# Weight preparation in the prologue: forming the transposed difference b12 − b11 on the tensor engine with a negated identity

A Trainium2 kernel in raw Bass, reviewed for correctness before it was run.

## The reference

~~~python
import numpy as np
import jax
import jax.numpy as jnp
def _softmax(x, axis=-1):
    return jax.nn.softmax(x, axis=axis)
def _gelu(x):
    return jax.nn.gelu(x, approximate=True)
def _silu(x):
    return jax.nn.silu(x)
def _sigmoid(x):
    return jax.nn.sigmoid(x)
def _layernorm(x, axis=-1, eps=1e-05):
    m = jnp.mean(x, axis=axis, keepdims=True)
    v = jnp.var(x, axis=axis, keepdims=True)
    return (x - m) / jnp.sqrt(v + eps)
def _scatter_add(tgt, idx, src, axis=0):
    return tgt.at[idx].add(src)
def _segment_sum(src, seg, n):
    return jax.ops.segment_sum(src, seg, n)
kernel_name = 'mk_adaln_ffn_d1_seqx_r4_cbbf86'
def setup_inputs(seed: int=0):
    np.random.seed(seed)
    _w = jnp.asarray
    def _rec_inputs():
        import jax
        import jax.numpy as jnp
        _rk = jax.random.key(seed)
        x = -7.109e-05 + 0.9999 * jax.random.normal(jax.random.fold_in(_rk, 1), (64, 64, 1024), jnp.float32)
        _lenS = 64 - jax.random.randint(jax.random.fold_in(_rk, 7), (64,), 0, max(1, 64 // 4) + 1, jnp.int32)
        _lenS2 = 64 - jax.random.randint(jax.random.fold_in(_rk, 8), (64,), 0, max(1, 64 // 4) + 1, jnp.int32)
        itok_B_0_15 = jax.random.randint(jax.random.fold_in(_rk, 11), (64,), 0, 16, jnp.int32)
        return (x, itok_B_0_15)
    x, itok_B_0_15 = _rec_inputs()
    def _L0_cond_setup():
        import jax, jax.numpy as jnp
        import numpy as np
        B, C, T = (64, 64, 1024)
        S, D = (16, 64)
        key = jax.random.key(seed)
        k1, k2, k3 = jax.random.split(key, 3)
        x = jax.random.normal(k1, (B, C, T), dtype=jnp.float32)
        condition = jax.random.randint(k2, (B,), 0, S, dtype=jnp.int64)
        bound = float(np.sqrt(6.0 / C))
        weights = jax.random.uniform(k3, (S, C, D), dtype=jnp.float32, minval=-bound, maxval=bound)
        return {'x': x, 'condition': condition, 'weights': weights}
    _L0_cond_all = _L0_cond_setup()
    _L0_cond_in = {k: v for k, v in _L0_cond_all.items() if k in ('weights',)}
    del _L0_cond_all
    def _L0_ffn_setup():
        import jax, jax.numpy as jnp
        import numpy as np
        NUM_EXPERTS = 4
        HIDDEN = 1024
        RANK = 8
        ALPHA = 8.0
        SCALE = ALPHA / RANK
        key = jax.random.key(seed)
        ks = jax.random.split(key, 6)
        B, T, H, E, R = (4, 1024, HIDDEN, NUM_EXPERTS, RANK)
        x = jax.random.normal(ks[0], (B, T, H), dtype=jnp.float32)
        W_up = jax.random.normal(ks[1], (H, H), dtype=jnp.float32) / np.sqrt(H)
        gate_w = jax.random.normal(ks[2], (E, H), dtype=jnp.float32) / np.sqrt(H)
        expert_bias = jnp.zeros((E,), dtype=jnp.float32)
        lora_A = jax.random.normal(ks[3], (E, R, H), dtype=jnp.float32) / np.sqrt(H)
        lora_B = jax.random.normal(ks[4], (E, H, R), dtype=jnp.float32) * 0.01
        return {'x': x, 'W_up': W_up, 'gate_w': gate_w, 'expert_bias': expert_bias, 'lora_A': lora_A, 'lora_B': lora_B}
    _L0_ffn_all = _L0_ffn_setup()
    _L0_ffn_in = {k: v for k, v in _L0_ffn_all.items() if k in ('W_up', 'gate_w', 'expert_bias', 'lora_A', 'lora_B')}
    del _L0_ffn_all
    return {'x': x, 'itok_B_0_15': itok_B_0_15, 'L0_cond_weights': _L0_cond_in['weights'], 'L0_ffn_W_up': _L0_ffn_in['W_up'], 'L0_ffn_gate_w': _L0_ffn_in['gate_w'], 'L0_ffn_expert_bias': _L0_ffn_in['expert_bias'], 'L0_ffn_lora_A': _L0_ffn_in['lora_A'], 'L0_ffn_lora_B': _L0_ffn_in['lora_B']}
def reference(x, itok_B_0_15, L0_cond_weights, L0_ffn_W_up, L0_ffn_gate_w, L0_ffn_expert_bias, L0_ffn_lora_A, L0_ffn_lora_B):
    import jax
    import jax.numpy as jnp
    def _L0_cond_ref(x, condition, weights):
        import jax, jax.numpy as jnp
        import numpy as np
        B, C, T = (64, 64, 1024)
        S, D = (16, 64)
        W = weights[condition]
        return jnp.einsum('bct,bcd->bdt', x, W)
    def _L0_ffn_ref(x, W_up, gate_w, expert_bias, lora_A, lora_B):
        import jax, jax.numpy as jnp
        import numpy as np
        NUM_EXPERTS = 4
        HIDDEN = 1024
        RANK = 8
        ALPHA = 8.0
        SCALE = ALPHA / RANK
        B, T, H = x.shape
        E = gate_w.shape[0]
        x_flat = x.reshape(-1, H)
        logits = x_flat @ gate_w.T + expert_bias
        top1 = jnp.argmax(logits, axis=-1)
        one_hot = jax.nn.one_hot(top1, E, dtype=x_flat.dtype)
        base_out = jnp.einsum('bth,oh->bto', x, W_up)
        z = jnp.einsum('nh,erh->ner', x_flat, lora_A)
        d = jnp.einsum('ner,ehr->neh', z, lora_B) * SCALE
        delta = jnp.einsum('neh,ne->nh', d, one_hot)
        return base_out + delta.reshape(B, T, H)
    x = x + _L0_ffn_ref(_L0_cond_ref(x, itok_B_0_15, L0_cond_weights), L0_ffn_W_up, L0_ffn_gate_w, L0_ffn_expert_bias, L0_ffn_lora_A, L0_ffn_lora_B)
    return x
_drawn_inputs = setup_inputs
def setup_inputs(seed=0):
    import zlib
    import numpy as np
    out = dict(_drawn_inputs(seed))
    spreads = {'L0_ffn_expert_bias': (0.0, 0.1)}
    factors = {}
    for name, (base, spread) in spreads.items():
        noise = np.random.default_rng([zlib.crc32(name.encode()), seed]).standard_normal(out[name].shape)
        drawn = base * np.exp(spread * noise) if base else spread * noise
        out[name] = jnp.asarray(drawn.astype(out[name].dtype))
    for name, factor in factors.items():
        out[name] = (out[name] * factor).astype(out[name].dtype)
    return out
~~~

## The kernel before

This version passed the check below.

Parts that the change does not touch are left out, as marked.

~~~python
import concourse.bass as bass
from concourse import mybir
from contextlib import ExitStack
def adaln_ffn_kernel(
    nc: bass.Bass,
    x: bass.AP,
    cond_index: bass.AP,
    cond_weights: bass.AP,
    w_up: bass.AP,
    gate_w: bass.AP,
    expert_bias: bass.AP,
    lora_a: bass.AP,
    lora_b: bass.AP,
    out: bass.AP,
):
    fp32 = mybir.dt.float32
    fp32r = mybir.dt.float32r
    i32 = mybir.dt.int32
    ALU = mybir.AluOpType
    ACT = mybir.ActivationFunctionType
    AX = mybir.AxisListType
    B, C, T = x.shape
    S, _, D = cond_weights.shape
    O, _ = w_up.shape
    E, R, _ = lora_a.shape
    P = 128
    KC = T // P
    OC = O // P
    KH = KC // 2
    OH = OC // 2
    HALF = T // 2
    ER = E * R
    GC = E + ER
    BANK = 512
    QUARTER = BANK // 2
    STRIP = 32
    BLOCKS = B // 4
    WARM_UP = 62
    ROUTE_STEPS = 7
# ... lines 40 to 42 left out
    OPS = ["a11", "a12", "a22", "s1", "s2", "s4", "s3"]
    ROUTED = ["a11", "a12", "s2", "s3"]
    WIDE = BANK + GC
    ctx = ExitStack()
    with ctx:
        def sb(name, shape, dt):
            return ctx.enter_context(nc.sbuf_tensor(name, shape, dt))
        def banks(name, n):
            return ctx.enter_context(nc.psum_tensor(name, [P, n, BANK], fp32))
        def sem(name):
            return ctx.enter_context(nc.semaphore(name))
# ... lines 54 to 57 left out
        w_raw = raw.enter_context(nc.sbuf_tensor("w_raw", [P, OH, T], fp32))
# ... lines 59 to 81 left out
        t_sb = early.enter_context(nc.sbuf_tensor("t_sb", [P, OH, BANK], fp32))
        b12_sb = early.enter_context(nc.sbuf_tensor("b12_sb", [P, OH, BANK], fp32))
        lora_b4 = early.enter_context(nc.sbuf_tensor("lora_b4", [P, OC, 4, ER], fp32))
        lora_b_sb = early.enter_context(nc.sbuf_tensor("lora_b_sb", [P, E, OC, R], fp32))
        router_sb = early.enter_context(nc.sbuf_tensor("router_sb", [GC, T], fp32))
        early.close()
        sb("gap_q", [P, 32], fp32)
        w_q = {n: sb(f"w_q{n}", [P, 2, 2, QUARTER], fp32r) for n in (5, 6, 7)}
        middle = ExitStack()
        rebuilt_b22 = middle.enter_context(nc.sbuf_tensor("rebuilt_b22", [P, 2, 2, 2, QUARTER], fp32))
        middle.close()
        hl_q = {n: sb(f"hl_q{n}", [P, 2, 2, P], fp32r) for n in (5, 6, 3, 7)}
        a22_even = sb("a22_even", [P, BANK], fp32)
        q_sum = {n: sb(f"q_sum{n}", [P, QUARTER], fp32) for n in (5, 6)}
        sb("gap_end", [P, 224], fp32)
        a11 = sb("a11", [P, BANK], fp32)
        a12 = sb("a12", [P, BANK], fp32)
        a21 = sb("a21", [P, BANK], fp32)
        a22 = sb("a22", [P, BANK], fp32)
        s1_sum = sb("s1_sum", [P, BANK], fp32)
        s2_sum = sb("s2_sum", [P, BANK], fp32)
        gate_diff = sb("gate_diff", [P, KH, GC], fp32)
        bias_sb = sb("bias_sb", [P, GC], fp32)
        partial = sb("partial", [P, GC], fp32)
        bank_x = banks("bank_x", 2)
        bank_y = banks("bank_y", 2)
        bank_b = banks("bank_b", 1)
        bank_c = banks("bank_c", 1)
        y_ps = banks("y_ps", 2)
        chains = [bank_x, bank_y]
        ident_zero = sem("ident_zero")
        ident_done = sem("ident_done")
        zeros_done = sem("zeros_done")
        const_done = sem("const_done")
        bias_zero = sem("bias_zero")
        pair_zero = sem("pair_zero")
        pair_loaded = [sem(f"pair_loaded{s}") for s in range(4)]
        index_loaded = sem("index_loaded")
        router_loaded = sem("router_loaded")
        bias_loaded = sem("bias_loaded")
        lora_b_loaded = sem("lora_b_loaded")
        lora_b_copied = sem("lora_b_copied")
        w_up_loaded = [sem(f"w_up_loaded{c}") for c in range(OC)]
        x_loaded = [sem(f"x_loaded{s}") for s in range(4)]
        stored = [sem(f"stored{t}") for t in range(2)]
        piece_stage = {b: [sem(f"{b}_{c}_stage") for c in range(OH)] for b in ("b11", "b21", "b12", "b22")}
        t_stage = {k: [sem(f"t{k}_{c}_stage") for c in range(OH)] for k in (1, 2, 3, 4)}
        gate_stage = sem("gate_stage")
        gate_diff_high = sem("gate_diff_high")
# ... lines 131 to 170 left out
        PAIRS = BLOCKS // 2 - 1
        LAST = BLOCKS - 1
# ... lines 173 to 180 left out
        SUM_AT = {5: 1, 6: 2, 3: 3, 7: 4}
        QUARTER_AT = {2: 1, 1: 2, 5: 3, 3: 4, 6: 5, 7: 6, 4: 7}
        FINE_AT = {5: 1, 7: 2, 6: 3, 4: 4}
# ... lines 184 to 191 left out
        TURNED, HIGH, LOW = 1, 2, 3
        FORMED = 1
        WEIGHT_OF = {"b11": "a11", "b21": "a12", "b22": "s4", 1: "s1", 2: "s2", 3: "s3", 4: "a22"}
        BANK_OF = {("b21", 0): (bank_b, 0), ("b11", 0): (bank_y, 0), ("b12", 0): (y_ps, 1),
# ... lines 196 to 200 left out
        LAST_TURNED = ("b21", 3)
        FIRST_Y = [(0, 1), (0, 0), (1, 0), (1, 1), (2, 0), (3, 0), (3, 1), (2, 1)]
        FIRST_Y_BANK = [(y_ps, 0), (y_ps, 0), (bank_x, 0), (y_ps, 0), (bank_c, 0), (bank_b, 0), (bank_c, 0), (bank_b, 0)]
        Y_AT = {name: n + 1 for n, name in enumerate(FIRST_Y)}
        def bank_of(name):
            bank, n = BANK_OF[name]
            return bank[:, n, :]
# ... lines 208 to 210 left out
        def by_k(ap):
            return ap.rearrange("q (k n) -> q k n", n=P)
        def t_place(k, c):
            return {1: t_sb[:, c, :], 2: b12_sb[:, c, :], 3: bank_of(("b11", c)), 4: bank_of(("b21", c))}[k]
        def strips(ap, j):
            return ap.rearrange("q (c j n) -> q j c n", j=4, n=STRIP)[:, j, :, :]
        def raw_slot(row):
            return row // OH * 2 + row % 2
        def low_sum(eng, k, c):
            eng.wait_ge(t_stage[k][c], HIGH)
            eng.tensor_tensor(turn_target(WEIGHT_OF[k], c, 1), by_k(t_place(k, c)),
                              turn_target(WEIGHT_OF[k], c, 0).bitcast(fp32), ALU.subtract).then_inc(t_stage[k][c], 1)
        def columns(ap, n):
            return ap[:, n * QUARTER:(n + 1) * QUARTER]
        def two(ap):
            return ap.rearrange("q (k n) -> q k n", k=2)
        QUARTER_SUM = {5: q_sum[5][:, :], 6: q_sum[6][:, :], 3: columns(a22_even, 1), 7: columns(a22_even, 0)}
        REBUILT = {(k, n): rebuilt_b22[:, k, n, :, :] for k in range(2) for n in range(2)}
        FINE_SUM = {5: REBUILT[0, 0], 7: REBUILT[0, 1], 6: REBUILT[1, 1], 4: REBUILT[1, 0]}
# ... lines 230 to 258 left out
        def _(sp):
            def load_pair(q, par, t):
                for b in range(2):
                    rows = slice(b * C, (b + 1) * C)
                    index = sp.value_load(index_sb[0:1, bass.ds(4 * q + 2 * t + b, 1)], min_val=0, max_val=S - 1)
                    sp.dma_start(cond_pair[rows, 2 * par + t, b * D:(b + 1) * D],
                                 cond_weights[bass.ds(index, 1), :, :].rearrange("s c d -> (s c) d"))\
                       .then_inc(pair_loaded[2 * par + t], 16)
            def load_first_pair(q, t):
                sp.wait_ge(index_loaded, 16)
                sp.wait_ge(pair_zero, 1)
                load_pair(q, q, t)
            def load_next_pair(q, par, t):
                sp.wait_ge(y_done, 4 * q + 2 * t - 6)
                load_pair(q, par, t)
            def load_w_up(row):
                c = row % OH
                if c >= 2:
                    for b in ("b11", "b21") if row < OH else ("b12", "b22"):
                        sp.wait_ge(piece_stage[b][c - 2], TURNED)
                sp.dma_start(w_raw[:, raw_slot(row), :], w_up[row * P:(row + 1) * P, :]).then_inc(w_up_loaded[row], 16)
            load_w_up(0)
            load_w_up(4)
            load_w_up(1)
            sp.dma_start(x_sb[:, 0, :], x_pairs[0]).then_inc(x_loaded[0], 16)
            load_first_pair(0, 0)
            load_w_up(5)
            load_w_up(2)
            load_w_up(6)
            load_first_pair(0, 1)
            sp.dma_start(x_sb[:, 1, :], x_pairs[1]).then_inc(x_loaded[1], 16)
# ... lines 290 to 302 left out
            def store_quarter(q, par, n):
                cols = slice(BANK + n * QUARTER, BANK + (n + 1) * QUARTER)
                sp.dma_start(out_pairs[2 * q, :, cols], x_sb[:, 2 * par, cols]).then_inc(stored[0], 16)
            def store_first_tile(q, par):
                sp.wait_ge(c11_out, q + 1)
# ... lines 308 to 349 left out
            load_next_pair(3, 1, 1)
            store_first_tile(1, 1)
            store_second_tile(1, 1)
            in_pairs(sp, even, odd)
            sp.wait_ge(stored[0], 32 * BLOCKS + 16)
            sp.wait_ge(stored[1], 32 * BLOCKS)
        @block.gpsimd
        def _(pool):
            pool.memset(ident[:, :], 0.0).then_inc(ident_zero, 1)
            pool.wait_ge(ident_zero, 1)
            pool.affine_select(out=ident[:, :], in_=ident[:, :], compare_op=ALU.not_equal, fill=1.0,
                               base=0, pattern=[[-1, P]], channel_multiplier=1).then_inc(ident_done, 1)
            pool.memset(bias_sb[:, :], 0.0).then_inc(bias_zero, 1)
            pool.memset(cond_pair[:, :, :], 0.0).then_inc(pair_zero, 1)
            for e in range(E):
                pool.memset(rank_w[:, e:e + 1], float(E - e)).then_inc(const_done, 1)
            def spread_lora():
                pool.wait_ge(lora_b_copied, 1)
                pool.tensor_copy(lora_b4[:, :, 1, :], lora_b4[:, :, 0, :])
                pool.tensor_tensor(lora_b4[:, :, 2, :].rearrange("p j (e r) -> p j e r", e=E),
                                   lora_b_sb[:, :, :, :].rearrange("p e j r -> p j e r"),
                                   lora_b4[:, :, 0, :].rearrange("p j (e r) -> p j e r", e=E), ALU.subtract)\
                    .then_inc(lora_b_copied, 1)
                pool.wait_ge(lora_b_copied, 2)
                pool.tensor_copy(lora_b4[:, :, 3, :], lora_b4[:, :, 2, :]).then_inc(lora_b_copied, 1)
# ... lines 375 to 402 left out
            def one(q):
                pool.wait_ge(low["s1"], q)
                for c in range(OH):
                    pool.wait_ge(t_stage[1][c], LOW)
                add_s1(pool, q)
                pool.wait_ge(low["s2"], q)
# ... lines 409 to 440 left out
        def _(act):
# ... lines 442 to 447 left out
            def move_first_y(t, h, to):
                act.wait_ge(y_done, Y_AT[t, h])
                act.activation(to[:, :], first_y_bank(t, h), ACT.Copy).then_inc(y_summed, 1)
            def round_operand(op, src, q, used):
                if used:
# ... lines 453 to 468 left out
                act.wait_ge(s2_added, q + 1)
                round_operand("s2", s2_sum, q, used)
            def round_s4(q, used):
                act.wait_ge(s4_added, q + 1)
                round_operand("s4", a12, q, used)
            def round_s3(q, used):
                act.wait_ge(s3_added, q + 1)
                round_operand("s3", a21, q, used)
            def round_piece(b, c):
                act.wait_ge(piece_stage[b][c], TURNED)
                act.activation(turn_target(WEIGHT_OF[b], c, 0), by_k(bank_of((b, c))), ACT.Copy)\
                   .then_inc(piece_stage[b][c], 1)
            def copy_b12(c):
                act.wait_ge(piece_stage["b12"][c], TURNED)
                act.activation(b12_sb[:, c, :], bank_of(("b12", c)), ACT.Copy).then_inc(piece_stage["b12"][c], 1)
            def round_sum(k, c):
                act.wait_ge(t_stage[k][c], FORMED)
                act.activation(turn_target(WEIGHT_OF[k], c, 0), by_k(t_place(k, c)), ACT.Copy).then_inc(t_stage[k][c], 1)
            def round_gate():
                halves = bank_of("gate")[:, 0:KC * GC].rearrange("q (h k c) -> q h k c", h=2, c=GC)
                act.wait_ge(gate_stage, TURNED)
                act.activation(gate_diff[:, :, :], halves[:, 0], ACT.Copy)
                act.activation(gate_target("a11", 0), halves[:, 0], ACT.Copy)
                act.activation(gate_target("a12", 0), halves[:, 1], ACT.Copy)
                act.activation(gate_target("s2", 0), halves[:, 1], ACT.Copy).then_inc(gate_stage, 1)
            def round_lora():
                act.wait_ge(lora_b_loaded, 16)
                act.activation(lora_b4[:, :, 0, :].rearrange("p j (e r) -> p j e r", e=E).bitcast(fp32r),
                               lora_b_sb[:, :, :, :].rearrange("p e j r -> p j e r"), ACT.Copy).then_inc(lora_b_copied, 1)
            def copy_lora(h):
                act.wait_ge(lora_stage[h], TURNED)
                act.activation(lora_columns(lora_b_hl[:, :], h), bank_of(f"lora{h}").rearrange("q (j p) -> q j p", p=P),
                               ACT.Copy).then_inc(lora_stage[h], 1)
            def round_gate_difference():
                act.wait_ge(gate_stage, LOW)
                act.activation(gate_target("s3", 0), gate_diff[:, :, :], ACT.Copy).then_inc(gate_diff_high, 1)
            def move_first_z(src):
                act.wait_ge(z_turned, 1)
                act.activation(z_t[0][:, :], src, ACT.Copy).then_inc(z_ready, 1)
            def wait_all_turned():
                b, c = LAST_TURNED
                act.wait_ge(piece_stage[b][c], TURNED)
            def move_z(q, par, t, bank):
                act.wait_ge(z_turned, 2 * q + t + 1)
                if not (isinstance(q, int) and q == 0):
                    act.wait_ge(delta22 if t else delta12, q)
                act.activation(z_t[t][:, :], bank[:, 0:P], ACT.Copy).then_inc(z_ready, 1)
            act.wait_ge(ident_done, 1)
            act.activation(z_t[0][:, :], ident[:, :], ACT.Copy)
            round_piece("b21", 0)
            round_piece("b11", 0)
            copy_b12(0)
            round_piece("b22", 0)
            round_gate()
            round_piece("b11", 1)
            round_piece("b21", 1)
            round_sum(2, 0)
            move_first_y(0, 1, a12)
            act.wait_ge(y_summed, Y_AT[0, 1])
            round_operand("a12", a12, 0, False)
            copy_b12(1)
            round_piece("b22", 1)
            move_first_y(0, 0, a11)
            round_gate_difference()
            round_sum(3, 0)
            act.wait_ge(y_summed, Y_AT[0, 0])
            round_operand("a11", a11, 0, False)
            copy_b12(2)
            round_sum(2, 1)
            round_piece("b11", 2)
            move_first_y(1, 0, a21)
            round_sum(3, 1)
            move_first_y(1, 1, a22)
            round_sum(4, 1)
            round_piece("b22", 2)
            round_lora()
            round_piece("b11", 3)
            copy_b12(3)
            round_sum(2, 2)
            round_sum(4, 0)
            round_piece("b22", 3)
            copy_lora(0)
            round_s2(0, False)
            copy_lora(1)
            round_sum(3, 3)
            round_sum(2, 3)
            round_piece("b21", 2)
            act.wait_ge(low["a11"], 1)
            act.wait_ge(s2_added, 1)
            act.wait_ge(s3_added, 1)
            move_first_y(2, 0, a11)
            round_sum(1, 1)
            round_sum(3, 2)
            round_piece("b21", 3)
            wait_all_turned()
            round_s3(0, False)
            round_s1(0, False)
            round_s4(0, False)
            round_sum(1, 3)
            round_sum(4, 2)
# ... lines 569 to 589 left out
            def round_even_a22(q, g):
# ... lines 591 to 593 left out
                else:
                    act.wait_ge(quarter_done, quarters(g - 1, 4))
                act.activation(hl["a22"][:, 0, :, :], by_k(a22_even[:, :]), ACT.Copy).then_inc(high["a22"], 1)
            def round_odd_a22(q, g):
                act.wait_ge(quarter_done, quarters(g, 2))
                act.activation(hl["a22"][:, 0, 2:4, :], two(columns(a22, 1)), ACT.Copy).then_inc(odd_high, 1)
            def round_quarter(n, g):
                act.wait_ge(quarter_sum, sums(g, n))
                act.activation(hl_q[n][:, 0, :, :], two(QUARTER_SUM[n]), ACT.Copy).then_inc(quarter_high, 1)
            def round_fine(n):
                act.wait_ge(fine_sum, FINE_AT[n])
                act.activation(fine_weight(n, 0), FINE_SUM[n], ACT.Copy).then_inc(fine_high, 1)
            def one(q):
                load_x(q + 1, 0, 0)
# ... lines 608 to 658 left out
        def _(pe):
# ... lines 660 to 663 left out
            def make_y(q, par, t):
                for d in range(2):
                    for j in range(4):
                        for b in range(2):
                            rows = slice(b * C, (b + 1) * C)
                            at = b * D + d * STRIP
                            mm = pe.matmul(y_ps[j * STRIP:(j + 1) * STRIP, b, d * QUARTER:(d + 1) * QUARTER],
                                           cond_pair[rows, 2 * par + t, at:at + STRIP],
                                           strips(x_sb[rows, 2 * par + t, :], j),
                                           start=True, stop=True, tile_position=(b * C, j * STRIP))
                mm.then_inc(y_done, 2)
            def make_first_y(t, h):
                pe.wait_ge(x_loaded[t], 16)
                pe.wait_ge(pair_loaded[t], 32)
                for k in range(KH):
                    mm = pe.matmul(first_y_bank(t, h)[:, k * P:(k + 1) * P],
                                   x_sb[:, t, (h * KH + k) * P:(h * KH + k + 1) * P], cond_pair[:, t, :],
                                   start=True, stop=True)
                mm.then_inc(y_done, 1)
            def turn(b, c):
                row, half = {"b11": (c, 0), "b21": (c, 1), "b12": (OH + c, 0), "b22": (OH + c, 1)}[b]
                pe.wait_ge(w_up_loaded[row], 16)
                for k in range(KH):
                    mm = pe.transpose(bank_of((b, c))[:, k * P:(k + 1) * P],
                                      w_raw[:, raw_slot(row), half * HALF + k * P:half * HALF + (k + 1) * P], ident[:, :])
                mm.then_inc(piece_stage[b][c], 1)
            def turn_gate():
                pe.wait_ge(router_loaded, 32)
                for k in range(KC):
                    mm = pe.transpose(bank_of("gate")[:, k * GC:(k + 1) * GC], router_sb[:, k * P:(k + 1) * P],
                                      ident[0:GC, 0:GC])
                mm.then_inc(gate_stage, 1)
            def turn_lora(h):
                pe.wait_ge(lora_b_copied, 3)
                for j in range(OH):
                    mm = pe.transpose(bank_of(f"lora{h}")[:, j * P:(j + 1) * P],
                                      lora_b4[:, h * OH + j, :, :].rearrange("p n q -> p (n q)"), ident[:, :])
                mm.then_inc(lora_stage[h], 1)
            def wait_piece_read(b, c):
                if b == "b11":
                    pe.wait_ge(t_stage[3][c], LOW)
                elif b == "b21":
                    pe.wait_ge(t_stage[4][c], LOW)
                elif b == "b22":
                    pe.wait_ge(piece_stage[b][c], LOW)
                    pe.wait_ge(t_stage[2][c], FORMED)
                else:
                    pe.wait_ge(piece_stage[b][c], HIGH)
            def wait_y_moved(t, h):
                pe.wait_ge(y_summed, Y_AT[t, h])
            def wait_pieces(b, half):
                for c in (2 * half, 2 * half + 1):
                    pe.wait_ge(piece_stage[b][c], LOW)
            def wait_sums(k, half):
                for c in (2 * half, 2 * half + 1):
                    pe.wait_ge(t_stage[k][c], LOW)
            def multiply_half(op, n, bank, fresh):
                pe.wait_ge(low[op], 1)
                cols = slice(QUARTER + GC, WIDE) if n else slice(0, QUARTER + GC)
                dst = bank[:, n, 0:QUARTER] if n else bank[:, 0, 0:QUARTER + GC]
                for k in range(KH):
                    for a, b in ((0, 0), (0, 1), (1, 0)):
                        mm = pe.matmul(dst, hl[op][:, a, k, :], w_of[op][:, b, k, cols],
                                       start=(fresh and k == 0 and a + b == 0),
                                       stop=(k == KH - 1 and a == 1), skip_group_check=not fresh)
                if n:
                    mm.then_inc(product_done[op], 1)
            def multiply(op, q, bank, fresh, ahead_of_last=None):
                pe.wait_ge(low[op], q + 1)
# ... lines 733 to 741 left out
                for k in range(KH):
                    for a, b in ((0, 0), (0, 1), (1, 0)):
                        if ahead_of_last and k == KH - 1 and a == 1:
                            ahead_of_last()
                        for dst, cols in pieces:
                            mm = pe.matmul(dst, hl[op][:, a, k, :], w[:, b, k, cols],
                                           start=(fresh and k == 0 and a + b == 0),
                                           stop=(k == KH - 1 and a == 1), skip_group_check=not fresh)
                mm.then_inc(product_done[op], 1)
            def add_delta(t, dst, src):
                return pe.matmul(dst, z_t[t][:, :], src, start=False, stop=True, skip_group_check=True)
            def add_delta_pair(t, bank):
                for n in range(2):
                    mm = add_delta(t, bank[:, n, 0:QUARTER], lora_b_hl[:, n * QUARTER:(n + 1) * QUARTER])
                return mm
            def turn_z(dst, q, t):
                pe.wait_ge(route_step, ROUTE_STEPS * (2 * q + t + 1))
                pe.transpose(dst, z_parts[:, :, :].rearrange("p n q -> p (n q)"), ident[:, :]).then_inc(z_turned, 1)
            def delta11_of(q, pair):
                pe.wait_ge(z_ready, 2 * q + 1)
# ... lines 762 to 780 left out
            def third_product(q, pair):
                pe.wait_ge(low["s4"], q + 1)
                for k in range(KH):
                    if k == KH - 1:
                        turn_second_z(q, pair)
                    for a, b in ((0, 0), (0, 1), (1, 0)):
                        mm = pe.matmul(bank_c[:, 0, :], hl["s4"][:, a, k, :], w_of["s4"][:, b, k, 0:BANK],
                                       start=(k == 0 and a + b == 0), stop=(k == KH - 1 and a == 1))
                mm.then_inc(product_done["s4"], 1)
                delta12_of(q)
            def warm_up(n, bank):
                for _ in range(n):
                    pe.matmul(bank[:, 0:P], zeros[:, :], zeros[:, :], start=True, stop=True)
            pe.wait_ge(zeros_done, 1)
            warm_up(8, bank_x[:, 1, :])
            pe.wait_ge(ident_done, 1)
            turn("b21", 0)
            turn("b11", 0)
            warm_up(2, bank_x[:, 1, :])
            turn("b12", 0)
            turn("b22", 0)
            turn_gate()
            wait_piece_read("b12", 0)
            turn("b11", 1)
            turn("b21", 1)
            make_first_y(0, 1)
            pe.wait_ge(gate_stage, LOW)
            turn("b12", 1)
            wait_piece_read("b22", 0)
            turn("b22", 1)
            wait_y_moved(0, 1)
            make_first_y(0, 0)
            wait_piece_read("b12", 1)
            turn("b11", 2)
            wait_y_moved(0, 0)
            turn("b12", 2)
            turn("b22", 2)
            wait_piece_read("b22", 1)
            make_first_y(1, 0)
            wait_piece_read("b12", 2)
            make_first_y(1, 1)
            wait_piece_read("b11", 0)
            wait_pieces("b21", 0)
            pe.wait_ge(gate_stage, LOW)
            multiply_half("a12", 0, bank_y, True)
            wait_y_moved(1, 1)
            turn("b11", 3)
            wait_piece_read("b11", 1)
            turn("b12", 3)
            wait_y_moved(1, 0)
            wait_pieces("b11", 0)
            pe.wait_ge(gate_stage, LOW)
            multiply_half("a11", 0, bank_x, True)
            wait_piece_read("b12", 3)
            turn("b22", 3)
            wait_piece_read("b22", 2)
            turn_lora(0)
            wait_piece_read("b21", 1)
            wait_pieces("b11", 1)
            multiply_half("a11", 1, bank_x, True)
            wait_piece_read("b21", 0)
            turn_lora(1)
            pe.wait_ge(lora_stage[0], HIGH)
            make_first_y(2, 0)
            wait_piece_read("b22", 3)
            turn("b21", 2)
            pe.wait_ge(lora_stage[1], HIGH)
            make_first_y(3, 0)
            wait_sums(2, 0)
# ... lines 850 to 857 left out
            wait_piece_read("b11", 2)
            wait_pieces("b21", 1)
            multiply_half("a12", 1, bank_y, True)
            wait_sums(3, 0)
# ... lines 862 to 867 left out
            multiply_half("s3", 1, bank_x, False)
            wait_piece_read("b21", 2)
            turn_z(y_ps[:, 1, 0:P], 0, 0)
            wait_y_moved(3, 1)
            wait_pieces("b22", 0)
            wait_pieces("b22", 1)
            multiply("s4", 0, bank_c, True)
            delta11_of(0, bank_y)
# ... lines 876 to 888 left out
            def one(q):
# ... lines 890 to 896 left out
                pe.wait_ge(p1_out, q + 1)
                multiply("s2", q, chain, False, lambda: wait_y_inputs(q + 1, 0, 0))
                make_y(q + 1, 0, 0)
                pe.wait_ge(p4_out, q)
# ... lines 901 to 904 left out
                pe.wait_ge(u2_out, q + 1)
                multiply("s3", q, chain, False, lambda: wait_y_inputs(q + 1, 0, 1))
                make_y(q + 1, 0, 1)
                third_product(q, pair)
                pe.wait_ge(u3_out, q + 1)
                second_delta(q, chain)
            def even(q, g):
# ... lines 912 to 916 left out
                pe.wait_ge(p1_out, q + 1)
                multiply("s2", q, chain, False, lambda: wait_y_inputs(q + 1, 1, 0))
                make_y(q + 1, 1, 0)
                pe.wait_ge(c12_out, q)
# ... lines 921 to 924 left out
                pe.wait_ge(u2_out, q + 1)
                multiply("s3", q, chain, False, lambda: wait_y_inputs(q + 1, 1, 1))
                make_y(q + 1, 1, 1)
                third_product(q, pair)
                pe.wait_ge(u3_out, q + 1)
                second_delta(q, chain)
            def quarter(bank, fresh, left, right):
                for k in range(2):
                    for a, b in ((0, 0), (0, 1), (1, 0)):
                        mm = pe.matmul(bank[:, 0, 0:QUARTER], left[:, a, k, :], right[:, b, k, :],
                                       start=(fresh and k == 0 and a + b == 0), stop=(k == 1 and a == 1),
                                       skip_group_check=not fresh)
                mm.then_inc(quarter_done, 1)
            def q1(g):
                quarter(bank_c, True, hl["a22"][:, :, 0:2, :], w_of["a22"][:, :, 0:2, 0:QUARTER])
# ... lines 940 to 995 left out
            def last_columns(n):
# ... lines 997 to 1001 left out
                pe.wait_ge(z_ready, 2 * LAST + 1)
                add_delta(0, dst, lora_b_hl[:, BANK + n * QUARTER:BANK + (n + 1) * QUARTER]).then_inc(delta12, 1)
            def close(q, g, chain, pair):
                pe.wait_ge(y_summed, 4 * q + 4)
# ... lines 1006 to 1011 left out
                pe.wait_ge(quarter_out, quarters(g, 6))
                q_of_sum(7, g, bank_c, False)
                pe.wait_ge(quarter_out, quarters(g, 3))
                multiply("s1", q, bank_b, True)
# ... lines 1016 to 1019 left out
                second_delta(q, chain)
                last_columns(1)
            one(1)
            in_pairs(pe, even, odd)
        @block.vector
        def _(dve):
            def low_piece(b, c):
                dve.wait_ge(piece_stage[b][c], HIGH)
                dve.tensor_tensor(turn_target(WEIGHT_OF[b], c, 1), by_k(bank_of((b, c))),
                                  turn_target(WEIGHT_OF[b], c, 0).bitcast(fp32), ALU.subtract)\
                   .then_inc(piece_stage[b][c], 1)
            def form_sum(k, c):
                if k == 1:
                    dve.wait_ge(piece_stage["b12"][c], HIGH)
                    dve.wait_ge(piece_stage["b11"][c], HIGH)
                    a, b = b12_sb[:, c, :], bank_of(("b11", c))
                elif k == 2:
                    dve.wait_ge(t_stage[1][c], FORMED)
                    dve.wait_ge(piece_stage["b22"][c], HIGH)
                    a, b = bank_of(("b22", c)), t_place(1, c)
                elif k == 3:
                    dve.wait_ge(t_stage[2][c], FORMED)
                    dve.wait_ge(piece_stage["b11"][c], LOW)
                    a, b = t_place(2, c), bank_of(("b11", c))
                else:
                    dve.wait_ge(t_stage[2][c], FORMED)
                    dve.wait_ge(piece_stage["b21"][c], LOW)
                    a, b = bank_of(("b21", c)), t_place(2, c)
                dve.tensor_tensor(t_place(k, c), a, b, ALU.subtract).then_inc(t_stage[k][c], 1)
            def low_gate():
                halves = bank_of("gate")[:, 0:KC * GC].rearrange("q (h k c) -> q h k c", h=2, c=GC)
                dve.wait_ge(gate_stage, HIGH)
                for to, half in (("a11", 0), ("a12", 1), ("s2", 1)):
                    dve.tensor_tensor(gate_target(to, 1), halves[:, half], gate_target(to, 0).bitcast(fp32),
# ... lines 1054 to 1139 left out
                dve.wait_ge(p5_out, q + 1)
                add_bank(bank_c, par, 0, 1).then_inc(c12_out, 1)
            def after_delta21(q, par):
                dve.wait_ge(delta21, q + 1)
                add_pair(chains[par], par, 1, 0).then_inc(c21_out, 1)
            def after_delta22(q, par):
                dve.wait_ge(delta22, q + 1)
                dve.wait_ge(u3_out, q + 1)
                add_bank(bank_b, par, 1, 1).then_inc(c22_out, 1)
            dve.memset(zeros[:, :], 0.0).then_inc(zeros_done, 1)
            low_piece("b21", 0)
            low_piece("b11", 0)
            form_sum(1, 0)
            low_piece("b22", 0)
            form_sum(2, 0)
            low_gate()
            form_sum(3, 0)
            low_piece("b11", 1)
            low_piece("b21", 1)
            form_sum(1, 1)
            low_piece("b22", 1)
            form_sum(2, 1)
            form_sum(4, 0)
            form_sum(3, 1)
            low_sum(dve, 3, 0)
            form_sum(4, 1)
            form_sum(1, 2)
            low_sum(dve, 3, 1)
            low_piece("b11", 2)
            low_sum(dve, 4, 1)
            form_sum(2, 2)
            low_piece("b22", 2)
            low_piece("b11", 3)
            form_sum(1, 3)
            low_sum(dve, 4, 0)
            form_sum(2, 3)
            low_piece("b22", 3)
            form_sum(3, 3)
            dve.wait_ge(bias_loaded, 16)
            dve.wait_ge(const_done, E)
            after_p1(0, 0)
            form_sum(3, 2)
            low_sum(dve, 3, 3)
            low_sum(dve, 2, 2)
            low_piece("b21", 2)
            low_sum(dve, 3, 2)
            low_gate_difference()
            low_piece("b21", 3)
            form_sum(4, 2)
            after_p6(0, 0)
            form_sum(4, 3)
            low_sum(dve, 4, 2)
            score_p2(0, 0)
# ... lines 1193 to 1226 left out
            def one(q):
# ... lines 1228 to 1236 left out
                turn_y(q + 1, 0, 1, a12)
                dve.wait_ge(lora_stage[1], HIGH)
                dve.wait_ge(t_stage[1][0], LOW)
                dve.wait_ge(t_stage[1][2], LOW)
                rebuild(0, 0)
                rebuild(0, 1)
# ... lines 1243 to 1296 left out
            def drain(n, g, bank, tile, half, after):
# ... lines 1298 to 1300 left out
                cols = columns(x_sb[:, tile, :], half)
                dve.tensor_tensor(cols, bank[:, 0, 0:QUARTER], cols, ALU.add).then_inc(quarter_out, 1)
            def odd(q, g, closing):
                low_quarter(5, g)
# ... lines 1305 to 1371 left out
_INS = ['x', 'itok_B_0_15', 'L0_cond_weights', 'L0_ffn_W_up', 'L0_ffn_gate_w', 'L0_ffn_expert_bias',
        'L0_ffn_lora_A', 'L0_ffn_lora_B']
def kernel(**inputs):
# ... lines 1375 to 1380 left out
    for name in _INS:
        a = _np.ascontiguousarray(inputs[name])
        arrays[f"in_{name}_dram"] = a
        args.append(nc.dram_tensor(f"in_{name}_dram", a.shape, _mybir.dt.from_np(a.dtype), kind="ExternalInput").ap())
    args.append(nc.dram_tensor("out_dram", inputs['x'].shape, _mybir.dt.float32, kind="ExternalOutput").ap())
# ... lines 1386 to 1389 left out
~~~

## The change

The prologue needs t1 = b12ᵀ − b11ᵀ for each of the four row chunks. Earlier it transposed b12, copied it to SBUF on the scalar engine and subtracted b11 on the vector engine. This version accumulates both transposes in one PSUM bank with two matmuls per 128 columns, one against `ident` and one against a new `neg_ident`, and the scalar engine copies the finished difference into `t_sb`. That removes four full-width vector subtractions, and the SBUF total is unchanged because `neg_ident` is taken out of `gap_end`.

~~~diff
--- before.py
+++ after.py
@@ -92,9 +92,10 @@
         middle.close()
         hl_q = {n: sb(f"hl_q{n}", [P, 2, 2, P], fp32r) for n in (5, 6, 3, 7)}
         a22_even = sb("a22_even", [P, BANK], fp32)
         q_sum = {n: sb(f"q_sum{n}", [P, QUARTER], fp32) for n in (5, 6)}
-        sb("gap_end", [P, 224], fp32)
+        neg_ident = sb("neg_ident", [P, P], fp32)
+        sb("gap_end", [P, 224 - P], fp32)
         a11 = sb("a11", [P, BANK], fp32)
         a12 = sb("a12", [P, BANK], fp32)
         a21 = sb("a21", [P, BANK], fp32)
         a22 = sb("a22", [P, BANK], fp32)
@@ -110,8 +111,10 @@
         y_ps = banks("y_ps", 2)
         chains = [bank_x, bank_y]
         ident_zero = sem("ident_zero")
         ident_done = sem("ident_done")
+        neg_zero = sem("neg_zero")
+        neg_done = sem("neg_done")
         zeros_done = sem("zeros_done")
         const_done = sem("const_done")
         bias_zero = sem("bias_zero")
         pair_zero = sem("pair_zero")
@@ -273,9 +276,9 @@
                 load_pair(q, par, t)
             def load_w_up(row):
                 c = row % OH
                 if c >= 2:
-                    for b in ("b11", "b21") if row < OH else ("b12", "b22"):
+                    for b in ("b21", "b12") if row < OH else ("b12", "b22"):
                         sp.wait_ge(piece_stage[b][c - 2], TURNED)
                 sp.dma_start(w_raw[:, raw_slot(row), :], w_up[row * P:(row + 1) * P, :]).then_inc(w_up_loaded[row], 16)
             load_w_up(0)
             load_w_up(4)
@@ -358,8 +361,12 @@
             pool.memset(ident[:, :], 0.0).then_inc(ident_zero, 1)
             pool.wait_ge(ident_zero, 1)
             pool.affine_select(out=ident[:, :], in_=ident[:, :], compare_op=ALU.not_equal, fill=1.0,
                                base=0, pattern=[[-1, P]], channel_multiplier=1).then_inc(ident_done, 1)
+            pool.memset(neg_ident[:, :], 0.0).then_inc(neg_zero, 1)
+            pool.wait_ge(neg_zero, 1)
+            pool.affine_select(out=neg_ident[:, :], in_=neg_ident[:, :], compare_op=ALU.not_equal, fill=-1.0,
+                               base=0, pattern=[[-1, P]], channel_multiplier=1).then_inc(neg_done, 1)
             pool.memset(bias_sb[:, :], 0.0).then_inc(bias_zero, 1)
             pool.memset(cond_pair[:, :, :], 0.0).then_inc(pair_zero, 1)
             for e in range(E):
                 pool.memset(rank_w[:, e:e + 1], float(E - e)).then_inc(const_done, 1)
@@ -477,11 +484,11 @@
             def round_piece(b, c):
                 act.wait_ge(piece_stage[b][c], TURNED)
                 act.activation(turn_target(WEIGHT_OF[b], c, 0), by_k(bank_of((b, c))), ACT.Copy)\
                    .then_inc(piece_stage[b][c], 1)
-            def copy_b12(c):
+            def copy_t1(c):
                 act.wait_ge(piece_stage["b12"][c], TURNED)
-                act.activation(b12_sb[:, c, :], bank_of(("b12", c)), ACT.Copy).then_inc(piece_stage["b12"][c], 1)
+                act.activation(t_place(1, c), bank_of(("b12", c)), ACT.Copy).then_inc(t_stage[1][c], 1)
             def round_sum(k, c):
                 act.wait_ge(t_stage[k][c], FORMED)
                 act.activation(turn_target(WEIGHT_OF[k], c, 0), by_k(t_place(k, c)), ACT.Copy).then_inc(t_stage[k][c], 1)
             def round_gate():
@@ -516,25 +523,25 @@
             act.wait_ge(ident_done, 1)
             act.activation(z_t[0][:, :], ident[:, :], ACT.Copy)
             round_piece("b21", 0)
             round_piece("b11", 0)
-            copy_b12(0)
+            copy_t1(0)
             round_piece("b22", 0)
             round_gate()
             round_piece("b11", 1)
             round_piece("b21", 1)
             round_sum(2, 0)
             move_first_y(0, 1, a12)
             act.wait_ge(y_summed, Y_AT[0, 1])
             round_operand("a12", a12, 0, False)
-            copy_b12(1)
+            copy_t1(1)
             round_piece("b22", 1)
             move_first_y(0, 0, a11)
             round_gate_difference()
             round_sum(3, 0)
             act.wait_ge(y_summed, Y_AT[0, 0])
             round_operand("a11", a11, 0, False)
-            copy_b12(2)
+            copy_t1(2)
             round_sum(2, 1)
             round_piece("b11", 2)
             move_first_y(1, 0, a21)
             round_sum(3, 1)
@@ -542,9 +549,9 @@
             round_sum(4, 1)
             round_piece("b22", 2)
             round_lora()
             round_piece("b11", 3)
-            copy_b12(3)
+            copy_t1(3)
             round_sum(2, 2)
             round_sum(4, 0)
             round_piece("b22", 3)
             copy_lora(0)
@@ -686,8 +693,18 @@
                 for k in range(KH):
                     mm = pe.transpose(bank_of((b, c))[:, k * P:(k + 1) * P],
                                       w_raw[:, raw_slot(row), half * HALF + k * P:half * HALF + (k + 1) * P], ident[:, :])
                 mm.then_inc(piece_stage[b][c], 1)
+            def form_t1(c):
+                pe.wait_ge(w_up_loaded[c], 16)
+                pe.wait_ge(w_up_loaded[OH + c], 16)
+                pe.wait_ge(neg_done, 1)
+                for k in range(KH):
+                    dst = bank_of(("b12", c))[:, k * P:(k + 1) * P]
+                    cols = slice(k * P, (k + 1) * P)
+                    pe.matmul(dst, w_raw[:, raw_slot(OH + c), cols], ident[:, :], start=True, stop=False)
+                    mm = pe.matmul(dst, w_raw[:, raw_slot(c), cols], neg_ident[:, :], start=False, stop=True)
+                mm.then_inc(piece_stage["b12"][c], 1)
             def turn_gate():
                 pe.wait_ge(router_loaded, 32)
                 for k in range(KC):
                     mm = pe.transpose(bank_of("gate")[:, k * GC:(k + 1) * GC], router_sb[:, k * P:(k + 1) * P],
@@ -707,9 +724,9 @@
                 elif b == "b22":
                     pe.wait_ge(piece_stage[b][c], LOW)
                     pe.wait_ge(t_stage[2][c], FORMED)
                 else:
-                    pe.wait_ge(piece_stage[b][c], HIGH)
+                    pe.wait_ge(t_stage[1][c], FORMED)
             def wait_y_moved(t, h):
                 pe.wait_ge(y_summed, Y_AT[t, h])
             def wait_pieces(b, half):
                 for c in (2 * half, 2 * half + 1):
@@ -796,25 +813,25 @@
             pe.wait_ge(ident_done, 1)
             turn("b21", 0)
             turn("b11", 0)
             warm_up(2, bank_x[:, 1, :])
-            turn("b12", 0)
+            form_t1(0)
             turn("b22", 0)
             turn_gate()
             wait_piece_read("b12", 0)
             turn("b11", 1)
             turn("b21", 1)
             make_first_y(0, 1)
             pe.wait_ge(gate_stage, LOW)
-            turn("b12", 1)
+            form_t1(1)
             wait_piece_read("b22", 0)
             turn("b22", 1)
             wait_y_moved(0, 1)
             make_first_y(0, 0)
             wait_piece_read("b12", 1)
             turn("b11", 2)
             wait_y_moved(0, 0)
-            turn("b12", 2)
+            form_t1(2)
             turn("b22", 2)
             wait_piece_read("b22", 1)
             make_first_y(1, 0)
             wait_piece_read("b12", 2)
@@ -825,9 +842,9 @@
             multiply_half("a12", 0, bank_y, True)
             wait_y_moved(1, 1)
             turn("b11", 3)
             wait_piece_read("b11", 1)
-            turn("b12", 3)
+            form_t1(3)
             wait_y_moved(1, 0)
             wait_pieces("b11", 0)
             pe.wait_ge(gate_stage, LOW)
             multiply_half("a11", 0, bank_x, True)
@@ -1028,13 +1045,9 @@
                 dve.tensor_tensor(turn_target(WEIGHT_OF[b], c, 1), by_k(bank_of((b, c))),
                                   turn_target(WEIGHT_OF[b], c, 0).bitcast(fp32), ALU.subtract)\
                    .then_inc(piece_stage[b][c], 1)
             def form_sum(k, c):
-                if k == 1:
-                    dve.wait_ge(piece_stage["b12"][c], HIGH)
-                    dve.wait_ge(piece_stage["b11"][c], HIGH)
-                    a, b = b12_sb[:, c, :], bank_of(("b11", c))
-                elif k == 2:
+                if k == 2:
                     dve.wait_ge(t_stage[1][c], FORMED)
                     dve.wait_ge(piece_stage["b22"][c], HIGH)
                     a, b = bank_of(("b22", c)), t_place(1, c)
                 elif k == 3:
@@ -1148,30 +1161,26 @@
                 add_bank(bank_b, par, 1, 1).then_inc(c22_out, 1)
             dve.memset(zeros[:, :], 0.0).then_inc(zeros_done, 1)
             low_piece("b21", 0)
             low_piece("b11", 0)
-            form_sum(1, 0)
             low_piece("b22", 0)
             form_sum(2, 0)
             low_gate()
             form_sum(3, 0)
             low_piece("b11", 1)
             low_piece("b21", 1)
-            form_sum(1, 1)
             low_piece("b22", 1)
             form_sum(2, 1)
             form_sum(4, 0)
             form_sum(3, 1)
             low_sum(dve, 3, 0)
             form_sum(4, 1)
-            form_sum(1, 2)
             low_sum(dve, 3, 1)
             low_piece("b11", 2)
             low_sum(dve, 4, 1)
             form_sum(2, 2)
             low_piece("b22", 2)
             low_piece("b11", 3)
-            form_sum(1, 3)
             low_sum(dve, 4, 0)
             form_sum(2, 3)
             low_piece("b22", 3)
             form_sum(3, 3)
~~~

## The check

The check is the build for the chip, then a run in the instruction-level simulator with its race detector on. The run must end, and the outputs must be finite and agree with the reference within bounds. The ways it can end:

A. it passes
B. a data race: two accesses to the same memory (SBUF, PSUM or DRAM) that nothing orders, a PSUM bank conflict among them
C. a semaphore race: a wait that different increments can meet, or an increment or clear that is not ordered with a wait and can change what the wait sees
D. deadlock or hang: instructions wait on each other for ever, whether the build finds the cycle, the simulator stops, or the run times out
E. NaN or inf turns up in an output or on the way
F. wrong values: finite, but they differ from the reference by more than the check allows
G. a read of memory that was never written or still holds another tile's data, or an access out of bounds
H. the build refuses the kernel: no space, an operand or instruction that the hardware rules do not allow, or a check of the builder such as low-precision accumulation
I. the chip stops the program with an error

## The review, before the run

**SBUF placement of `neg_ident` (least trusted).** The tensors declared after `early.close()` reuse the bytes of the `early` stack. Sizes below are in fp32 words per partition, with P=128, OH=4, OC=8, E=4, ER=32 and GC=36.

- Early stack: `t_sb` 0–2048, `b12_sb` 2048–4096, `lora_b4` 4096–5120, `lora_b_sb` 5120–5376, `router_sb` 5376–6400.
- After the close: `gap_q` 0–32, three `w_q` to 3104, four `hl_q` to 5152 (`rebuilt_b22` was closed first), `a22_even` to 5664, two `q_sum` to 6176, old `gap_end` 6176–6400.

Both sums come to exactly 6400. So `gap_end` was not spare room. It kept `a11`, `a12` and the rest, which the prologue writes, clear of the live early tensors. The new `neg_ident` takes 6176–6304, which is columns 800–928 of `router_sb`. That tensor is `[GC, T]`, so the two share partitions 0–35.

The lifetimes overlap:
- Pool writes `neg_ident` right after `ident`, by memset and then `affine_select`. Its only wait is `neg_zero`, its own semaphore.
- Two DMAs write `router_sb` (`pe.wait_ge(router_loaded, 32)`). Their issue is in omitted lines. `turn_gate` needs them early, and SP issues none in its visible opening, so the start of another queue, probably scalar, is likely.
- PE reads `neg_ident` in `form_t1(0)` before `turn_gate` waits on `router_loaded`. It reads it again in `form_t1(1)` to `form_t1(3)`, after the router data has landed.

No visible line orders Pool's writes, or the read in `form_t1(0)`, against the router DMAs. `neg_done` is awaited only by PE. The values lose under either order. Either gate/LoRA columns 800–927 are overwritten by the negated identity, or the first 36 rows of `neg_ident` become router weights. If the router DMA sits on SP behind `load_w_up(2)`, the new wait on b12[0] orders it. On a chip the failure would then be wrong t1 for c = 1..3 instead of a race.

**w_raw reuse: safe.** Rows 2 and 3 now wait for `("b21", "b12")`. `form_t1(c-2)` follows `turn("b11", c-2)` in PE order, so its increment covers all three readers. Rows 6 and 7 wait for b12 and b22, which are both readers of that slot.

**Semaphores: safe.** `piece_stage["b12"]` now stops at 1, and the visible waits for HIGH on it are gone. `t_stage[1][c]` still counts three: `copy_t1`, `round_sum`, then the low part. `wait_piece_read("b12", c)` now waits on `t_stage[1][c]` FORMED, set after the bank is copied.

**Deadlock: none found.** `form_t1(0)` needs rows 0 and 4, the first two loads. `form_t1(1)` needs rows 1 and 5, whose `load_w_up` calls wait for no piece. `form_t1(2)` needs rows 2 and 6, released by chunk 0. `form_t1(3)` needs rows 3 and 7, released by chunk 1.

**t_sb, b12_sb and the b11 bank: safe.** t2 still goes to `b12_sb`, after t1 is FORMED. t3 overwrites the b11 bank only after `piece_stage["b11"]` reaches LOW, and t1 no longer reads that bank.

**PSUM accumulation: safe.** Each 128-column group is start then stop, finished before the next. By the Trainium skill's PSUM page, a later start clears the bank's written bits but not its data, so finished columns survive.

**Numerics and operands: safe apart from the overlap.** lhsT.T @ ident is the transpose and the second matmul subtracts b11. Operands are fp32, as in the existing transposes.

Chances: A 7%, B 70%, C 2%, D 2%, E 1%, F 15%, G 2%, H 1%, I 0%.
Forecast: B

## The result

The version failed with a data race.

~~~text
RaceCondition: Single-core race (core 0)
WRITE(router_sb) without proper synchronization with prior op WRITE(neg_ident) which is Pool instruction #8, but this WRITE is only synchronized with Pool instructions through #4. The current op is SDMA packets on HWDGE queue of Activation (qActDynamicHW) engines 0,1,2,3 (#1 on engine 0).
Prior Instruction I-754 :  PL Memset out=[dt.float32@neg_ident_set:[[128, 128], [1, 128]]] mode=Const constant=0  update:S[neg_zero]++1
Current Instruction I-947 : ACT DMACopy out=[dt.float32@router_sb_set:[[1024, 4], [1, 1024]]] in=[dt.float32@in_L0_ffn_gate_w_dram_set:[[1024, 4], [1, 1024]]] queue=qActDynamicHW mode=Copy oob_is_err=True cce_op=AluOpType.bypass single_packet=False ant_dge_precooked=True  update:S[router_loaded]+=16
~~~

## The repair

A later version passed the same check. Against the failing version:

~~~diff
--- before.py
+++ after.py
@@ -87,29 +87,29 @@
         early.close()
         sb("gap_q", [P, 32], fp32)
         w_q = {n: sb(f"w_q{n}", [P, 2, 2, QUARTER], fp32r) for n in (5, 6, 7)}
         middle = ExitStack()
         rebuilt_b22 = middle.enter_context(nc.sbuf_tensor("rebuilt_b22", [P, 2, 2, 2, QUARTER], fp32))
         middle.close()
         hl_q = {n: sb(f"hl_q{n}", [P, 2, 2, P], fp32r) for n in (5, 6, 3, 7)}
         a22_even = sb("a22_even", [P, BANK], fp32)
         q_sum = {n: sb(f"q_sum{n}", [P, QUARTER], fp32) for n in (5, 6)}
-        neg_ident = sb("neg_ident", [P, P], fp32)
-        sb("gap_end", [P, 224 - P], fp32)
+        sb("gap_end", [P, 224], fp32)
         a11 = sb("a11", [P, BANK], fp32)
         a12 = sb("a12", [P, BANK], fp32)
         a21 = sb("a21", [P, BANK], fp32)
         a22 = sb("a22", [P, BANK], fp32)
         s1_sum = sb("s1_sum", [P, BANK], fp32)
         s2_sum = sb("s2_sum", [P, BANK], fp32)
         gate_diff = sb("gate_diff", [P, KH, GC], fp32)
         bias_sb = sb("bias_sb", [P, GC], fp32)
         partial = sb("partial", [P, GC], fp32)
+        neg_ident = z_parts[:, :, :].rearrange("p n q -> p (n q)")
         bank_x = banks("bank_x", 2)
         bank_y = banks("bank_y", 2)
         bank_b = banks("bank_b", 1)
         bank_c = banks("bank_c", 1)
         y_ps = banks("y_ps", 2)
         chains = [bank_x, bank_y]
         ident_zero = sem("ident_zero")
         ident_done = sem("ident_done")
         neg_zero = sem("neg_zero")
@@ -356,21 +356,21 @@
             in_pairs(sp, even, odd)
             sp.wait_ge(stored[0], 32 * BLOCKS + 16)
             sp.wait_ge(stored[1], 32 * BLOCKS)
         @block.gpsimd
         def _(pool):
             pool.memset(ident[:, :], 0.0).then_inc(ident_zero, 1)
             pool.wait_ge(ident_zero, 1)
             pool.affine_select(out=ident[:, :], in_=ident[:, :], compare_op=ALU.not_equal, fill=1.0,
                                base=0, pattern=[[-1, P]], channel_multiplier=1).then_inc(ident_done, 1)
-            pool.memset(neg_ident[:, :], 0.0).then_inc(neg_zero, 1)
+            pool.memset(neg_ident, 0.0).then_inc(neg_zero, 1)
             pool.wait_ge(neg_zero, 1)
-            pool.affine_select(out=neg_ident[:, :], in_=neg_ident[:, :], compare_op=ALU.not_equal, fill=-1.0,
+            pool.affine_select(out=neg_ident, in_=neg_ident, compare_op=ALU.not_equal, fill=-1.0,
                                base=0, pattern=[[-1, P]], channel_multiplier=1).then_inc(neg_done, 1)
             pool.memset(bias_sb[:, :], 0.0).then_inc(bias_zero, 1)
             pool.memset(cond_pair[:, :, :], 0.0).then_inc(pair_zero, 1)
             for e in range(E):
                 pool.memset(rank_w[:, e:e + 1], float(E - e)).then_inc(const_done, 1)
             def spread_lora():
                 pool.wait_ge(lora_b_copied, 1)
                 pool.tensor_copy(lora_b4[:, :, 1, :], lora_b4[:, :, 0, :])
                 pool.tensor_tensor(lora_b4[:, :, 2, :].rearrange("p j (e r) -> p j e r", e=E),
@@ -696,19 +696,19 @@
                 mm.then_inc(piece_stage[b][c], 1)
             def form_t1(c):
                 pe.wait_ge(w_up_loaded[c], 16)
                 pe.wait_ge(w_up_loaded[OH + c], 16)
                 pe.wait_ge(neg_done, 1)
                 for k in range(KH):
                     dst = bank_of(("b12", c))[:, k * P:(k + 1) * P]
                     cols = slice(k * P, (k + 1) * P)
                     pe.matmul(dst, w_raw[:, raw_slot(OH + c), cols], ident[:, :], start=True, stop=False)
-                    mm = pe.matmul(dst, w_raw[:, raw_slot(c), cols], neg_ident[:, :], start=False, stop=True)
+                    mm = pe.matmul(dst, w_raw[:, raw_slot(c), cols], neg_ident, start=False, stop=True)
                 mm.then_inc(piece_stage["b12"][c], 1)
             def turn_gate():
                 pe.wait_ge(router_loaded, 32)
                 for k in range(KC):
                     mm = pe.transpose(bank_of("gate")[:, k * GC:(k + 1) * GC], router_sb[:, k * P:(k + 1) * P],
                                       ident[0:GC, 0:GC])
                 mm.then_inc(gate_stage, 1)
             def turn_lora(h):
                 pe.wait_ge(lora_b_copied, 3)
~~~

## Which parts matter

Each of these was run through the same check:

- only the part of the repair at lines 107 to 107 (from `bank_x = banks("bank_x", 2)`) of the failing version: passed the check

## Why

The fault is the address of the new tensor: `neg_ident = sb("neg_ident", [P, P], fp32)`, paid for by shrinking `gap_end` to `224 - P`. Tensors declared after `early.close()` take the bytes that the `early` stack released, yet the prologue still uses the early tensors. In fp32 words per partition, the early stack is `t_sb` 2048, `b12_sb` 2048, `lora_b4` 1024, `lora_b_sb` 256 and `router_sb` 1024, or 6400 in all. `router_sb` fills words 5376 to 6399.

From the same start, `gap_q`, `w_q`, `hl_q`, `a22_even` and `q_sum` end at 6176. The old `gap_end` of 224 ended at exactly 6400. `neg_ident` therefore covers words 6176 to 6303, which are columns 800 to 927 of `router_sb`. Some lines around the stacks are left out, but the tool reports the same pair of tensors.

Pool writes `neg_ident` straight after `ident`, waiting only for `neg_zero`, its own semaphore. `neg_done` is awaited only in `form_t1`, on PE, in the code shown. The gate weights are loaded by a DMA on the Activation queue. The tool says that this DMA is ordered only after Pool instructions through #4, while the memset of `neg_ident` is #8. The two writes are unordered, hence the message. Which instruction #4 is, and where that DMA is issued, are not shown.

A semaphore alone between these two writes would not have cured it. In PE order `form_t1(0)` comes before `turn_gate()`, and `form_t1(1)` to `form_t1(3)` come after it. Both tensors must hold their data at `turn_gate()`, so they cannot share bytes, whichever write goes first. This variant was not run.

The cure is the one line placed before `bank_x = banks("bank_x", 2)`: `neg_ident = z_parts[:, :, :].rearrange("p n q -> p (n q)")`. Run alone, it passed. In that run the old `sb("neg_ident", ...)` still reserves its bytes, but the name is bound again before any engine program uses it. No instruction then touches the overlapping bytes through it. This is a real cure and not a silenced check, because the negated identity now lives elsewhere.

The visible order supports the new home. PE reads `neg_ident` last in `form_t1(3)`. `copy_t1(3)` waits for that chunk and raises `t_stage[1][3]`. `form_sum(2, 3)` waits for it, and in the vector program it stands before `after_p1(0, 0)`. So any vector write to `z_parts` from there on follows the last read. PE's first shown `turn_z` also comes after `form_t1(3)`. The lines that write `z_parts` are left out; only the passing runs cover them.

Restoring `gap_end` to 224, dropping the old declaration, and replacing `neg_ident[:, :]` by `neg_ident` are not needed for the pass. They tidy up after the move. The rest of the change passes unaltered in that run: the signed accumulation, `copy_t1`, the new waits in `load_w_up` and the removed vector subtractions.

## On a chip

Yes, it would do harm: the two tensors are the same SBUF bytes, so on a chip either columns of `router_sb` hold the negated identity, or the first rows of `neg_ident` hold router weights, and the gate weights or t1 come out wrong. This rests on the layout arithmetic and PE order in the code, with the Trainium skill's architecture overview, which calls unsynchronised access to the same memory a real hazard; no chip run is shown.

## The review in hindsight

The review named both the cause and the letter. The deciding step was adding up the two allocation stacks, finding that "Both sums come to exactly 6400", and reading from it that `gap_end` was a guard and not free space. That put `neg_ident` on columns 800 to 927 of `router_sb`.

It then looked for an edge between Pool's writes and the router load, and found that only PE awaits `neg_done`. With the DMA's issue not visible, it took the scalar queue as the likely one, and the tool confirmed the Activation queue. It also kept open what would follow if SP issued the load.

It showed too that the values are lost whichever write comes first, so a different address was needed and not merely an ordering. Its "safe" lines agree with the run of the one-line part, which kept the rest of the change and passed.

## What to carry to other kernels

When a new tensor is carved out of a padding tensor, add up the declared sizes on both sides of the closed allocation stack and see what the padding lies over. Padding can be there to keep an early write off bytes that are still in use. If both tensors must hold their data at the same instruction, a semaphore cannot make the overlap safe. If another buffer is borrowed instead, check that its own first write comes after the last borrowed read, name the wait that orders the two, and check that no other tensor in use lies over its bytes.
